# A change to a kernel

A Trainium2 kernel in raw Bass. Each change is traced through the code before it is run; then its result is given, and at the end why.

## The inputs

From the reference program:

~~~python
kernel_name = 'mk_xattn_ffn_d1_seqx_r4_d2e700'
~~~

The reference program's inputs, by name, type and shape:

~~~text
x: float32 [4, 512, 256]
ctx_1024: float32 [4, 64, 256]
L0_xattn_Wq: float32 [256, 256]
L0_xattn_bq: float32 [256]
L0_xattn_Wk: float32 [256, 256]
L0_xattn_bk: float32 [256]
L0_xattn_Wv: float32 [256, 256]
L0_xattn_bv: float32 [256]
L0_xattn_We: float32 [256, 256]
L0_xattn_be: float32 [256]
L0_ffn_router_w: float32 [256, 8]
L0_ffn_router_b: float32 [8]
L0_ffn_expert_up: float32 [8, 1024, 256]
L0_ffn_expert_down: float32 [8, 256, 1024]
~~~

## The kernel

This version passes the check below. Parts that the changes do not touch are left out, as marked.

~~~python
from contextlib import ExitStack
import concourse.bass as bass
from concourse import mybir
from concourse.alu_op_type import AluOpType as ALU
F32 = mybir.dt.float32
F32R = mybir.dt.float32r
BF16 = mybir.dt.bfloat16
I32 = mybir.dt.int32
U32 = mybir.dt.uint32
ACT = mybir.ActivationFunctionType
AX_X = mybir.AxisListType.X
P = 128
B, L, D = 4, 512, 256
S, H, HE = 64, 16, 16
NE, FF, TOPK = 8, 1024, 2
T = B * L
LT = L // P
NTOK = T // P
KD = D // P
KF = FF // P
MINT = 2
NT = T * TOPK // P + MINT * (NE - TOPK)
NTAB = NT + 3
EPS = 1e-5
SCALE = HE ** -0.5
XROW = D + NE
COLS = NTOK
MAPC = NE * COLS + 32
_at = 0
CONST = {}
for _name, _n in (("ident", P), ("iota", P), ("upper", P), ("ones", P), ("head", 8), ("densel", 2 * 32),
                  ("tile", 1), ("tile2", 1), ("step", COLS - 1), ("flip", NE), ("token", NTOK), ("spare", 1),
                  ("power", 16), ("expert", NE), ("sel", 8 * P), ("feat", KD * P)):
    CONST[_name] = (_at, _at + _n)
    _at += _n
NCONST = _at
EARLY = CONST["sel"][0]
def constants():
    import numpy as np
    c = np.zeros((P, NCONST), np.float32)
    p = np.arange(P)
    def part(name):
        a, b = CONST[name]
        return c[:, a:b]
    part("ident")[:] = np.eye(P)
    part("iota")[:] = np.arange(P)
    part("upper")[:] = p[:, None] < p[None, :]
    part("ones")[:] = 1
    part("head")[:] = p[:, None] // HE == np.arange(8)
    sel = part("sel").reshape(P, 8, P)
    feat = part("feat").reshape(P, KD, P)
    for r in range(32):
        for j in range(8):
            sel[r, j] = (r % H) == 2 * j + p // S
        head = 8 * (r // 2 % 2) + 2 * (r // 4 % 4) + r % 2
        for k in range(KD):
# ... lines 57 to 69 left out
def build(nc, x, ctx_t, ctx_t2, wq, wk, wv, we, bqk, bv, be, router_w, router_b, up, down, const, out, rows):
    with ExitStack() as ctx:
        def sb(name, shape, dt=F32):
            return ctx.enter_context(nc.sbuf_tensor(name, shape, dt))
        def ps(name, shape, dt=F32):
            return ctx.enter_context(nc.psum_tensor(name, shape, dt))
        def sem(name):
            return ctx.enter_context(nc.semaphore(name))
        cst = sb("cst", [P, NCONST])
        def c(name):
            a, b = CONST[name]
            return cst[:, a:b]
# ... lines 82 to 92 left out
        one_r = sb("one_r", [64, P], F32R)
        bias = sb("bias", [P, 2, KD])
        bv_b = sb("bv_b", [P, D])
        v_b = sb("v_b", [P, D])
        ctxT = sb("ctxT", [P, KD, B * S])
        ctxT2 = sb("ctxT2", [P, KD, B, 2 * S])
        kT_h, kT_l = sb("kT_h", [P, KD, B * S]), sb("kT_l", [P, KD, B * S])
        v_all = sb("v_all", [P, B, D])
        xall = sb("xall", [P, NTOK, D])
        stat1 = sb("stat1", [P, NTOK, 6])
        mv1 = sb("mv1", [P, NTOK, 2])
        var1 = sb("var1", [P, NTOK])
        rstd1 = sb("rstd1", [P, NTOK])
        xn = sb("xn", [P, LT, D])
        xnT_h, xnT_l = sb("xnT_h", [P, KD, L], F32R), sb("xnT_l", [P, KD, L], F32R)
        qk_h, qk_l = sb("qk_h", [P, 2, KD, L], F32R), sb("qk_l", [P, 2, KD, L], F32R)
        q_h, q_l = qk_h[:, 0, :, :], qk_l[:, 0, :, :]
        kbd_h, kbd_l = (part[:, 1, :, :].rearrange("p k (h s) -> p k h s", h=8) for part in (qk_h, qk_l))
        vbd = sb("vbd", [P, 8, 32])
        nmax = sb("nmax", [P, LT, H])
        nmx = sb("nmx", [P, LT, P])
        nmxT = sb("nmxT", [P, L], F32R)
        prob = sb("prob", [P, 4, L])
        wraw = prob
# ... lines 117 to 149 left out
        on = sb("on", [P, NE])
# ... lines 151 to 166 left out
        se = sb("se", [P, 4], I32)
        less_r, more_r = sb("less_r", [32, NE], F32R), sb("more_r", [32, NE], F32R)
        x_early = [part.rearrange("p (t n) -> p t n", t=2) for part in
                   (ctxT2[:, :, :, :].rearrange("p k b s -> p (k b s)")[:, 0:2 * XROW],
                    v_all[:, :, :].rearrange("p b n -> p (b n)")[:, 0:2 * XROW])]
        h_early = prob[:, :, :].rearrange("p i l -> p (i l)")
        he_h, he_l = (part[:, :, :, :].rearrange("p a k l -> p (a k l)") for part in (qk_h, qk_l))
        raw = xall[:, :, :].rearrange("p t d -> p (t d)")
        hbuf = raw01[:, 0, :]
        y = [x2T[:, n, :, :].rearrange("p k l -> p (k l)") for n in (0, 2)]
        osb = x2T[:, 1, :, :].rearrange("p k l -> p (k l)")
        xT_h, xT_l = xnT_h[:, 0, 0:D], xnT_l[:, 0, 0:D]
        hT_h = q_h[:, :, :].rearrange("p k l -> p (k l)")
        hT_l = q_l[:, :, :].rearrange("p k l -> p (k l)")
        bankM = ps("bankM", [P, 512])
        bankA = ps("bankA", [P, 2, 512])
        bankB0 = ps("bankB0", [P, 512])
        bankB1 = ps("bankB1", [P, 512])
        bankC = ps("bankC", [P, 3, 512])
        bankB = [bankB0, bankB1]
# ... lines 187 to 196 left out
        a_const, a_wsplit, a_k, a_v, a_xT, a_q, a_nmT, a_exp = (
            sem(n) for n in "a_const a_wsplit a_k a_v a_xT a_q a_nmT a_exp".split())
# ... lines 199 to 202 left out
        v_wsplit, v_k, v_stat1, v_var1, v_xn, v_xT, v_q, v_max = (
            sem(n) for n in "v_wsplit v_k v_stat1 v_var1 v_xn v_xT v_q v_max".split())
# ... lines 205 to 214 left out
        g_zero, g_kbd, g_vbd, g_rstd1, g_rstd2, g_rw, v_one, v_w01 = (
            sem(n) for n in "g_zero g_kbd g_vbd g_rstd1 g_rstd2 g_rw v_one v_w01".split())
        g_gi, g_si, a_be, v_be, g_vb = (
            sem(n) for n in "g_gi g_si a_be v_be g_vb".split())
        p_kv, p_xT, p_q, p_s, p_nmT, p_sT, p_av, p_denT = (
            sem(n) for n in "p_kv p_xT p_q p_s p_nmT p_sT p_av p_denT".split())
        p_rdT, p_bc, p_proj, p_x2T, p_lg, p_pos, p_map, p_lgT = (
            sem(n) for n in "p_rdT p_bc p_proj p_x2T p_lg p_pos p_map p_lgT".split())
        p_fin, p_tab, p_fxT, p_fhT, p_up, p_dn = (
            sem(n) for n in "p_fin p_tab p_fxT p_fhT p_up p_dn".split())
        block = ctx.enter_context(nc.Block())
        @block.sync
        def _(sp):
            x_t = x.rearrange("(t p) d -> p t d", p=P)
            sp.dma_start(xall[:, 0:LT, :], x_t[:, 0:LT, :]).then_inc(d_x0, 16)
            sp.dma_start(cst[:, 0:EARLY], const[:, 0:EARLY]).then_inc(d_const, 16)
            def rows_of(a):
                return a.rearrange("(k p) n -> p k n", p=P)
            def raw_w(n):
                return wraw[:, n, :].rearrange("p (k n) -> p k n", k=KD)
            sp.dma_start(raw_w(1), rows_of(wk)).then_inc(d_k, 16)
            sp.dma_start(ctxT[:, :, :], rows_of(ctx_t)).then_inc(d_k, 16)
            sp.dma_start(bias[:, :, :], bqk.rearrange("p (j k) -> p j k", k=KD)).then_inc(d_k, 16)
            sp.dma_start(raw_w(0), rows_of(wq)).then_inc(d_q, 16)
            sp.dma_start(xall[:, LT:NTOK, :], x_t[:, LT:NTOK, :]).then_inc(d_x, 16)
            sp.dma_start(raw_w(2), rows_of(wv)).then_inc(d_v, 16)
            sp.dma_start(ctxT2[:, :, :, :].rearrange("p k b s -> p k (b s)"), rows_of(ctx_t2)).then_inc(d_v, 16)
            sp.dma_start(raw_w(3), rows_of(we)).then_inc(d_we, 16)
            sp.dma_start(cst[:, EARLY:NCONST], const[:, EARLY:NCONST]).then_inc(d_sel, 16)
            sp.wait_ge(g_rw, 1)
            sp.dma_start(rw[:, :, 0:NE], rows_of(router_w)).then_inc(d_w, 16)
            sp.dma_start(bv_b[:, :], bv.rearrange("(a n) -> a n", a=1).broadcast_to([P, D])).then_inc(d_w, 16)
            sp.dma_start(be_b[:, :], be.rearrange("(a n) -> a n", a=1).broadcast_to([64, D])).then_inc(d_w, 16)
            sp.dma_start(rb[:, :], router_b.rearrange("(a n) -> a n", a=1).broadcast_to([P, NE])).then_inc(d_w, 16)
            sp.wait_ge(g_zero, 2)
            zeros = zero_r[:, :].bitcast(F32)
            zeros_d = zeros.rearrange("p (a n) -> p a n", a=1).broadcast_to([P, KD, P])
            sp.dma_start(rows[T:T + P, 0:D].rearrange("p (a n) -> p a n", a=KD), zeros_d).then_inc(d_zero, 16)
            sp.dma_start(rows[T:T + P, D:XROW], zeros[:, 0:NE]).then_inc(d_zero, 16)
            sp.dma_start(rows[T - L:T, :].rearrange("(p t) (a n) -> p (t a) n", p=P, n=88),
                         zeros[:, 0:88].rearrange("p (a n) -> p a n", a=1).broadcast_to([P, 3 * LT, 88])).then_inc(d_zero, 16)
            sp.dma_start(out[T:T + P, :].rearrange("p (a n) -> p a n", a=KD), zeros_d).then_inc(d_zero, 16)
            def load01(i):
                if not (isinstance(i, int) and i == 0):
                    sp.wait_ge(v_w01, 2 * i)
                sp.dma_start(raw01[:, 0, :], up[bass.ds(i, 1)].rearrange("a p n -> (a p) n")).then_inc(d_raw01, 16)
                sp.dma_start(raw01[:, 1, :], down[bass.ds(i, 1)].rearrange("a p n -> (a p) n")).then_inc(d_raw01, 16)
            def store(g):
                sp.wait_ge(v_x1, 2 * g + 2)
                sp.dma_start(out[bass.ds(g * L, L), :].rearrange("(t p) d -> p t d", p=P),
                             xall[:, bass.ds(g * LT, LT), :]).then_inc(d_x1, 16)
                sp.wait_ge(v_comb, g + 1)
                if isinstance(g, int) and g == B - 1:
                    for e in range(2):
                        sp.wait_ge(d_early[e], 32)
                sp.dma_start(rows[bass.ds(g * L, L), :].rearrange("(t p) d -> p t d", p=P),
                             xr[:, :, :]).then_inc(d_rows, 16)
            load01(0)
            with sp.Fori(1, B) as i:
                load01(i)
                store(i - 1)
            store(B - 1)
            sp.wait_ge(d_x1, 16 * B)
            for e in range(2, NE):
                for q in range(8):
                    if e > 2 and q % 2 == 0:
                        sp.wait_ge(v_wlo, 8 + 4 * (e - 3) + q // 2 + 1)
                    src = (up if q < 4 else down)[2 * e + q // 2 % 2]
                    sp.dma_start(raw[:, q * 512:(q + 1) * 512], src[:, (q % 2) * 512:(q % 2 + 1) * 512])\
                        .then_inc(d_rawu if q < 4 else d_rawd, 16)
        @block.gpsimd
        def _(pool):
# ... lines 287 to 291 left out
            g.memset(rdm[:, :, :], 0.0).then_inc(g_zero, 1)
            def rstd(out_, var_, n):
                return g.tensor_tensor(out_, var_, c("power")[:, 0:n], ALU.pow)
            def halves_rstd2(b):
                for n in range(2):
                    pool.wait_ge(v_var2, 2 * b + n + 1)
                    rstd(rstd2[:, 2 * n:2 * n + 2], var2[:, 2 * n:2 * n + 2], 2).then_inc(g_rstd2, 1)
            def key_blocks(b):
                pool.wait_ge(a_k, 2)
                pool.wait_ge(v_k, 2)
                if not (isinstance(b, int) and b == 0):
                    pool.wait_ge(p_sT, 8 * b)
                for part, src in ((kbd_h, kT_h), (kbd_l, kT_l)):
                    for k in range(KD):
                        cols = src[:, k, bass.ds(b * S, S)].rearrange("p (a s) -> p a s", a=1)
                        g.tensor_tensor(part[:, k, :, :], cols.broadcast_to([P, 8, S]),
                                        c("head").rearrange("p (h a) -> p h a", a=1).broadcast_to([P, 8, S]),
                                        ALU.mult).then_inc(g_kbd, 1)
            def value_blocks(b):
                pool.wait_ge(a_v, 2)
                if not (isinstance(b, int) and b == 0):
                    pool.wait_ge(p_av, 16 * b)
                g.tensor_tensor(v_b[:, :], v_all[:, bass.ds(b, 1), :].rearrange("p a n -> p (a n)"), bv_b[:, :], ALU.add)\
                    .then_inc(g_vb, 1)
                pool.wait_ge(g_vb, b + 1)
                g.tensor_tensor(vbd[:, :, :].rearrange("p j (h e) -> p j h e", h=2),
                                v_b[:, :].rearrange("p (j h e) -> p j h e", h=2, e=HE),
                                c("densel")[:, 0:2].rearrange("p (a h b) -> p a h b", a=1, b=1)
                                .broadcast_to([P, 8, 2, HE]), ALU.mult).then_inc(g_vbd, 1)
            pool.wait_ge(d_const, 16)
            pool.wait_ge(v_var1, 1)
# ... lines 323 to 329 left out
            def settle():
                g.tensor_tensor(prime[0:1, 2:3], prime[0:1, 3:4], prime[0:1, 3:4], ALU.add)
# ... lines 332 to 344 left out
            def add_early(e, t):
                pool.wait_ge(a_ye, 2 * e + t + 1)
                if e or t:
                    pool.wait_ge(d_add, 32 * e + 16 * t)
                g.indirect_dma_start(out, bass.IndirectOffsetOnAxis(se[:, 2 * e + t:2 * e + t + 1], 0),
                                     xn[:, 2 * e + t, :], None,
                                     bounds_check=T + P - 1, compute_op=ALU.add).then_inc(d_add, 16)
# ... lines 352 to 355 left out
            pool.wait_ge(d_rows, 16 * B)
            def gather(t, ring, nth, col=None):
                if col is None:
                    col = pool.value_load(tcol_i[:, bass.ds(t, 1)], min_val=0, max_val=MAPC - 1)
# ... lines 360 to 369 left out
            def add(t, n):
                col = pool.value_load(tcol_i[:, bass.ds(t, 1)], min_val=0, max_val=MAPC - 1)
                g.tensor_copy(idx_s[:, n:n + 1], slot[:, bass.ds(col, 1)]).then_inc(g_si, 1)
                pool.wait_ge(g_si, t + 1)
                pool.wait_ge(d_add, 16 * t + 64)
                pool.wait_ge(v_y, t + 1)
                settle()
                g.indirect_dma_start(out, bass.IndirectOffsetOnAxis(idx_s[:, n:n + 1], 0), y[n], None,
                                     bounds_check=T + P - 1, compute_op=ALU.add).then_inc(d_add, 16)
# ... lines 379 to 402 left out
        def _(act):
            a = nc.scalar
            def attention_constants():
                act.wait_ge(d_const, 16)
                a.activation(upper_bf[:, :], c("upper"), ACT.Identity).then_inc(a_const, 1)
                a.activation(ones_bf[:, :], c("ones"), ACT.Identity).then_inc(a_const, 1)
                act.wait_ge(d_sel, 16)
                a.activation(sel_r[:, :, :], c("sel").rearrange("p (j n) -> p j n", j=8), ACT.Identity)\
                    .then_inc(a_const, 1)
                a.activation(feat_r[:, :, :], c("feat").rearrange("p (j n) -> p j n", j=KD), ACT.Identity)\
                    .then_inc(a_const, 1)
            def weight_high(part, n):
                a.activation(part[:, :, :], wraw[:, n, :].rearrange("p (k n) -> p k n", k=KD), ACT.Identity)\
                    .then_inc(a_wsplit, 1)
            def keys():
                for k in range(KD):
                    act.wait_ge(p_kv, k + 1)
                    act.wait_ge(d_k, 48)
                    a.activation(kT_h[:, k, :].bitcast(F32R), bankC[:, k, 0:B * S], ACT.Identity, bias=bias[:, 1, k:k + 1])\
                        .then_inc(a_k, 1)
            def values(n):
                act.wait_ge(p_kv, 3 + n)
                a.activation(v_all[:, 2 * n:2 * n + 2, :].rearrange("p b d -> p (b d)"), bankA[:, n, :], ACT.Identity)\
                    .then_inc(a_v, 1)
            def x_high(b, n):
                bank = bankA[:, 1, :] if isinstance(b, int) and b == 0 and n else bankB1
                act.wait_ge(p_xT, 2 * b + n + 1)
                a.activation(xnT_h[:, :, n * 256:(n + 1) * 256].rearrange("p k (t l) -> p t k l", t=2),
                     bank[:, :].rearrange("p (t k l) -> p t k l", t=2, k=KD), ACT.Identity).then_inc(a_xT, 1)
            def q_high(b):
                for n, k in enumerate((1, 0)):
                    act.wait_ge(p_q, KD * b + n + 1)
                    a.activation(q_h[:, k, :], bankB[k][:, :], ACT.Identity, bias=bias[:, 0, k:k + 1])\
                        .then_inc(a_q, 1)
            def max_turn(b):
                act.wait_ge(p_nmT, b + 1)
                a.activation(nmxT[:, :], bankC[:, 2, :], ACT.Identity).then_inc(a_nmT, 1)
            def exps(b, js):
                for j in js:
                    act.wait_ge(p_sT, 8 * b + j + 1)
                    if j >= 4:
                        act.wait_ge(p_av, 16 * b + 2 * (j - 3))
                    elif not (isinstance(b, int) and b == 0):
                        act.wait_ge(p_av, 16 * b)
                    a.activation(prob[:, j % 4, :], bankC[:, j % 3, :], ACT.Exp, scale=SCALE).then_inc(a_exp, 1)
            def den_copy(b):
                act.wait_ge(p_av, 16 * b + 16)
                a.activation(den[:, :], bankB0[:, :], ACT.Identity).then_inc(a_den, 1)
            def av_copy(b, k):
                act.wait_ge(p_av, 16 * b + 8 * k + 8)
                a.activation(av[:, k, :], bankA[:, k, :], ACT.Identity).then_inc(a_av, 1)
            def rden_turn(b):
                act.wait_ge(p_rdT, b + 1)
                a.activation(rdT[:, :], bankA[:, 1, :], ACT.Identity).then_inc(a_rdT, 1)
            def att_high(b):
                for k in range(KD):
                    act.wait_ge(v_att, KD * b + k + 1)
                    a.activation(at_h[:, k, :], av[:, k, :], ACT.Identity).then_inc(a_at, 1)
            def x2_turn(b):
                for n in range(2):
                    act.wait_ge(p_x2T, 2 * b + n + 1)
                    a.activation(x2T[:, 2 * n:2 * n + 2, :, :].rearrange("p t k l -> p (t k l)"), bankA[:, n, :], ACT.Identity)\
                        .then_inc(a_x2T, 1)
            def logit_copy(b):
                act.wait_ge(p_lg, b + 1)
                a.activation(lgT[:, :], bankB0[:, 0:P], ACT.Identity).then_inc(a_lgT, 1)
            def router_exp(b):
                act.wait_ge(v_lg, 3 * b + 3)
                a.activation(ex[:, :, :], lgs[:, :, :], ACT.Exp).then_inc(a_ex, 1)
            def high01(i):
                act.wait_ge(d_raw01, 32 * (i + 1))
                a.activation(up_flat[:, 0, bass.ds(i, 1), :], raw01[:, 0:1, :], ACT.Identity).then_inc(a_w01, 1)
                a.activation(dn_flat[:, bass.ds(4 * i, 4), 0, :], raw01[:, 1, :].rearrange("p (c n) -> p c n", c=4), ACT.Identity)\
                    .then_inc(a_w01, 1)
            up_flat = up_w[:, :, :, :, :].rearrange("p h b k n -> p h (b k) n")
            dn_flat = dn_w[:, :, :, :, :].rearrange("p b k h n -> p (b k) h n")
            keys()
            act.wait_ge(d_q, 16)
            weight_high(wq_h, 0)
            x_high(0, 0)
            x_high(0, 1)
            q_high(0)
            values(0)
            attention_constants()
            act.wait_ge(d_we, 16)
            weight_high(we_h, 3)
            act.wait_ge(d_w, 64)
            a.activation(be_r[:, :], be_b[:, :], ACT.Identity).then_inc(a_be, 1)
            high01(0)
            values(1)
# ... lines 493 to 520 left out
            def x_high_early(e, bank):
                act.wait_ge(p_xe, e + 1)
                a.activation(xnT_h[:, e, :], bank, ACT.Identity).then_inc(a_xe, 1)
            def gelu_early(e, b):
                act.wait_ge(p_ue, 4 * e + b + 1)
                o = slice(b * 512, (b + 1) * 512)
                a.activation(he_h[:, o], bankC[:, b % 2, :], ACT.Gelu)
                a.activation(h_early[:, o], bankC[:, b % 2, :], ACT.Gelu).then_inc(a_ge, 1)
            def result_early(e):
                act.wait_ge(p_de, e + 1)
                for t in range(2):
                    a.activation(xn[:, 2 * e + t, :], bankC[:, 2, t * D:(t + 1) * D], ACT.Identity,
                                 scale=x_early[e][:, t, D + e:D + e + 1]).then_inc(a_ye, 1)
# ... lines 534 to 545 left out
            result_early(1)
            a.activation(prime[:, 0:1], c("ones")[:, 0:1], ACT.Gelu).then_inc(a_whi, 8)
            def x_high_f(t):
                act.wait_ge(p_fxT, t + 1)
                a.activation(xT_h, bankA[:, 0, 0:D], ACT.Identity).then_inc(a_fxT, 1)
            def h_high(t):
                for n in range(2):
                    act.wait_ge(p_fhT, 2 * t + n + 1)
                    a.activation(hT_h[:, n * 512:(n + 1) * 512], bankB[n][:, :], ACT.Identity).then_inc(a_fhT, 1)
            def gelu(t, n):
                act.wait_ge(p_up, 2 * t + n + 1)
                a.activation(hbuf[:, n * 512:(n + 1) * 512], bankC[:, n, :], ACT.Gelu).then_inc(a_gelu, 1)
            def low_part(t):
                act.wait_ge(p_dn, t + 1)
                act.wait_ge(v_gate, t + 1)
                a.activation(osb, bankC[:, 2, D:2 * D], ACT.Identity, scale=gate[:, bass.ds(t, 1)]).then_inc(a_osb, 1)
# ... lines 562 to 579 left out
            def tile(t):
                gelu(t, 0)
                x_high_f(t + 1)
                gelu(t, 1)
                split = act.value_load(split_i[:, bass.ds(t, 1)], min_val=2, max_val=127)
                sp_e, other, nraw = split // 16, 1 - split % 2, split // 2 % 8
                weights_high(sp_e, other, nraw, 0)
                low_part(t - 1)
                h_high(t)
                weights_high(sp_e, other, nraw, 1)
# ... lines 590 to 601 left out
        def _(dve):
# ... lines 603 to 611 left out
            def settle(n):
                v.memset(prime[:, n:n + 1], 0.0)
            def stats1(t0, n, tiles_per):
                for k in range(n):
                    v.bn_stats(stat1[:, t0 + k, :], xall[:, t0 + k, :]).then_inc(v_stat1, 1)
            def aggr1(t0, n, base):
                for k in range(n):
                    dve.wait_ge(v_stat1, base + k + 1)
                    v.bn_aggr(mv1[:, t0 + k, :], stat1[:, t0 + k, :]).then_inc(v_stat1, 1)
                dve.wait_ge(v_stat1, base + 2 * n)
                v.tensor_scalar(var1[:, t0:t0 + n], mv1[:, t0:t0 + n, 1], EPS, None, ALU.add).then_inc(v_var1, 1)
            def norm1(b):
                if isinstance(b, int) and b == 0:
                    dve.wait_ge(g_rstd1, 1)
                else:
                    dve.wait_ge(g_rstd1, 2)
                    dve.wait_ge(p_xT, 2 * b)
                for k in range(LT):
                    tt = b * LT + k
                    v.tensor_scalar(xn[:, k, :], xall[:, bass.ds(tt, 1), :].rearrange("p a d -> p (a d)"),
                                        mv1[:, bass.ds(tt, 1), 0], rstd1[:, bass.ds(tt, 1)],
                                        ALU.subtract, ALU.mult).then_inc(v_xn, 1)
            def x_low(b, n):
                bank = bankA[:, 1, :] if isinstance(b, int) and b == 0 and n else bankB1
                dve.wait_ge(a_xT, 2 * b + n + 1)
                o = slice(n * 256, (n + 1) * 256)
                v.tensor_tensor(xnT_l[:, :, o].rearrange("p k (t l) -> p t k l", t=2),
                                    bank[:, :].rearrange("p (t k l) -> p t k l", t=2, k=KD),
                                    xnT_h[:, :, o].bitcast(F32).rearrange("p k (t l) -> p t k l", t=2),
                                    ALU.subtract).then_inc(v_xT, 1)
            def q_low(b):
                for n, k in enumerate((1, 0)):
                    dve.wait_ge(a_q, KD * b + n + 1)
                    v.scalar_tensor_tensor(out=q_l[:, k, :], in0=bankB[k][:, :], scalar=bias[:, 0, k:k + 1],
                                               in1=q_h[:, k, :].bitcast(F32), op0=ALU.add, op1=ALU.subtract)\
                                                   .then_inc(v_q, 1)
            def maxima(b, t):
                for k in range(KD):
                    n = KD * t + k
                    dve.wait_ge(p_s, 8 * b + n + 1)
                    v.tensor_reduce(nmax[:, t, 8 * k:8 * k + 8],
                                        bankC[:, n % 3, :].rearrange("p (h s) -> p h s", h=8), AX_X, ALU.max,
                                        negate=True).then_inc(v_max, 1)
            def max_split(b):
                dve.wait_ge(v_max, 8 * b + 8)
                v.tensor_copy(nmx[:, :, 0:H].bitcast(F32R), nmax[:, :, :]).then_inc(v_nmh, 1)
                dve.wait_ge(v_nmh, b + 1)
                v.tensor_tensor(nmx[:, :, H:2 * H].bitcast(F32R), nmax[:, :, :], nmx[:, :, 0:H], ALU.subtract)\
                    .then_inc(v_nml, 1)
            def rden_split(b):
# ... lines 662 to 668 left out
                dve.wait_ge(v_rdh, b + 1)
                v.tensor_tensor(lo.bitcast(F32R), rden[:, :, :, :], hi, ALU.subtract).then_inc(v_rdl, 1)
            def att(b):
                for k in range(KD):
                    dve.wait_ge(a_av, KD * b + k + 1)
                    dve.wait_ge(p_bc, KD * b + k + 1)
                    v.tensor_tensor(av[:, k, :], bankA[:, k, :], av[:, k, :], ALU.mult).then_inc(v_att, 1)
            def att_low(b):
                for k in range(KD):
                    dve.wait_ge(a_at, KD * b + k + 1)
                    v.tensor_tensor(at_l[:, k, :], av[:, k, :], at_h[:, k, :].bitcast(F32), ALU.subtract)\
                        .then_inc(v_at, 1)
            def low01(i):
                dve.wait_ge(d_raw01, 32 * (i + 1))
                dve.wait_ge(a_w01, 2 * (i + 1))
                v.tensor_tensor(up_flat[:, 1, bass.ds(i, 1), :], raw01[:, 0:1, :],
                                up_flat[:, 0, bass.ds(i, 1), :].bitcast(F32), ALU.subtract).then_inc(v_w01, 1)
                v.tensor_tensor(dn_flat[:, bass.ds(4 * i, 4), 1, :],
                                raw01[:, 1, :].rearrange("p (c n) -> p c n", c=4),
                                dn_flat[:, bass.ds(4 * i, 4), 0, :].bitcast(F32), ALU.subtract).then_inc(v_w01, 1)
            up_flat = up_w[:, :, :, :, :].rearrange("p h b k n -> p h (b k) n")
            dn_flat = dn_w[:, :, :, :, :].rearrange("p b k h n -> p (b k) h n")
            def residual_norm2(b):
# ... lines 692 to 710 left out
                for k in range(LT):
                    dve.wait_ge(g_rstd2, 2 * b + k // 2 + 1)
                    v.tensor_scalar(xr[:, k, 0:D], xall[:, bass.ds(b * LT + k, 1), :].rearrange("p a d -> p (a d)"),
                                    mv2[:, k, 0:1], rstd2[:, k:k + 1], ALU.subtract, ALU.mult).then_inc(v_xn2, 1)
            def bc3(ap, n):
                return ap.rearrange("p (q a) -> p q a", a=1).broadcast_to([P, ap.shape[1], n])
            def logits(b):
                dve.wait_ge(p_lgT, b + 1)
                v.tensor_tensor(lg[:, :, :], bankB0[:, P:2 * P].rearrange("p (t e) -> p t e", t=LT)[:, :, 0:NE],
                                    rb[:, :].rearrange("p (a e) -> p a e", a=1).broadcast_to([P, LT, NE]), ALU.add)\
                                        .then_inc(v_lg, 1)
                dve.wait_ge(v_lg, 3 * b + 1)
                v.tensor_reduce(lmax[:, :], lg[:, :, :], AX_X, ALU.max, negate=True).then_inc(v_lg, 1)
                dve.wait_ge(v_lg, 3 * b + 2)
                v.tensor_tensor(lgs[:, :, :], lg[:, :, :], bc3(lmax[:, :], NE), ALU.add).then_inc(v_lg, 1)
# ... lines 726 to 752 left out
            def count(b):
                v.tensor_reduce(mtot[:, :], msum[:, :, :].rearrange("p t e -> p e t"), AX_X, ALU.add)\
                    .then_inc(v_mtot, 1)
                dve.wait_ge(v_mtot, b + 1)
                dve.wait_ge(p_pos, b + 1)
                v.tensor_tensor(seen[:, :], seen[:, :], mtot[:, :], ALU.add).then_inc(v_seen, 1)
                dve.wait_ge(v_seen, 2 * b + 3)
                v.tensor_copy(seen_bf[:, :], seen[:, :]).then_inc(v_seen, 1)
            def ranks(b, counts):
                dve.wait_ge(p_pos, b + 1)
                v.tensor_tensor(pk[:, :, :, :], mk[:, :, :, :],
                                    counts[:, 0:LT * NE].rearrange("p (a t e) -> p a t e", a=1, t=LT)
                                    .broadcast_to([P, TOPK, LT, NE]), ALU.mult).then_inc(v_pos, 1)
                dve.wait_ge(v_pos, 4 * b + 1)
                v.tensor_reduce(rank[:, :], pk[:, :, :, :].rearrange("p k t e -> p (k t) e"), AX_X, ALU.add)\
# ... lines 768 to 783 left out
                v.tensor_tensor(val[:, :].rearrange("p (k t) -> p k t", k=TOPK), tok,
                                    lrow[:, :].rearrange("p (k t) -> p k t", k=TOPK), ALU.subtract).then_inc(v_key, 1)
            def puts(b, half):
                dve.wait_ge(v_key, 3 * b + 3)
                for q in range(4 * half, 4 * half + 4):
                    dve.wait_ge(p_map, 8 * b + max(q - 3, 0) + 1)
                    v.tensor_scalar(hot[:, q % 4, :], c("iota"), lrow[:, q:q + 1], None, ALU.is_equal)\
                        .then_inc(v_hot, 1)
                    v.tensor_scalar(put[:, q % 4, :], c("iota"), key[:, q:q + 1], val[:, q:q + 1],
                                        ALU.is_equal, ALU.mult).then_inc(v_put, 1)
            dve.wait_ge(d_x0, 16)
            stats1(0, LT, LT)
            aggr1(0, LT, 0)
            norm1(0)
            for k in range(KD):
                dve.wait_ge(a_k, k + 1)
                v.scalar_tensor_tensor(out=kT_l[:, k, :].bitcast(F32R), in0=bankC[:, k, 0:B * S],
                                       scalar=bias[:, 1, k:k + 1], in1=kT_h[:, k, :],
                                       op0=ALU.add, op1=ALU.subtract).then_inc(v_k, 1)
            def weight_low(low, high, n):
                v.tensor_tensor(low[:, :, :], wraw[:, n, :].rearrange("p (k n) -> p k n", k=KD),
                                high[:, :, :].bitcast(F32), ALU.subtract).then_inc(v_wsplit, 1)
            dve.wait_ge(a_wsplit, 1)
            weight_low(wq_l, wq_h, 0)
            x_low(0, 0)
# ... lines 809 to 857 left out
            def x_low_early(e, bank):
                dve.wait_ge(a_xe, e + 1)
                v.tensor_tensor(xnT_l[:, e, :], bank, xnT_h[:, e, :].bitcast(F32), ALU.subtract).then_inc(v_xe, 1)
            def h_low_early(e, b):
                dve.wait_ge(a_ge, 4 * e + b + 1)
                o = slice(b * 512, (b + 1) * 512)
                v.tensor_tensor(he_l[:, o], h_early[:, o], he_h[:, o].bitcast(F32), ALU.subtract).then_inc(v_he, 1)
            dve.wait_ge(p_map, 8 * (B - 1) + 1)
            v.tensor_scalar(se[:, :].rearrange("p (e c) -> p e c", e=2),
# ... lines 867 to 893 left out
            v.tensor_scalar(slot[:, NE * COLS:MAPC], c("iota")[:, 0:32], 0.0, c("spare"), ALU.mult, ALU.add)\
# ... lines 895 to 902 left out
            v.tensor_tensor_scan(tend[:, :], c("ones")[:, 0:NE], ntile[:, :], 0.0, ALU.mult, ALU.add)\
# ... lines 904 to 950 left out
            def x_low_f(t, ring, nth):
                e = 0 if isinstance(t, int) and t < MINT else dve.value_load(te_i[:, bass.ds(t, 1)], min_val=0, max_val=NE - 1)
                dve.wait_ge(d_gather[ring], 16 * (nth + 1))
                v.tensor_copy(gate[:, bass.ds(t, 1)], xr[:, ring, bass.ds(D + e, 1)]).then_inc(v_gate, 1)
                dve.wait_ge(a_fxT, t + 1)
                v.tensor_tensor(xT_l, bankA[:, 0, 0:D], xT_h.bitcast(F32), ALU.subtract).then_inc(v_fxT, 1)
            def h_low(t):
                for n in range(2):
                    dve.wait_ge(a_fhT, 2 * t + n + 1)
                    o = slice(n * 512, (n + 1) * 512)
                    v.tensor_tensor(hT_l[:, o], bankB[n][:, :], hT_h[:, o].bitcast(F32), ALU.subtract)\
                        .then_inc(v_fhT, 1)
            def result(t, n):
                dve.wait_ge(a_osb, t + 1)
                if not (isinstance(t, int) and t == 0):
                    dve.wait_ge(d_add, 16 * (t - 1) + 64)
                v.scalar_tensor_tensor(out=y[n], in0=bankC[:, 2, 0:D], scalar=gate[:, bass.ds(t, 1)],
                                           in1=osb, op0=ALU.mult, op1=ALU.add).then_inc(v_y, 1)
# ... lines 969 to 991 left out
            def tile(t, ring, nth):
                x_low_f(t + 1, ring, nth)
                split = dve.value_load(split_i[:, bass.ds(t, 1)], min_val=2, max_val=127)
                sp_e, other = split // 16, 1 - split % 2
                weights_low(sp_e, other, 0)
                result(t - 1, ring)
                h_low(t)
                weights_low(sp_e, other, 1)
# ... lines 1000 to 1011 left out
        def _(pe):
            mm = nc.tensor.matmul
            ident = c("ident")
            def three(out_, left_h, left_l, right_h, right_l, first, last):
                mm(out_, left_h, right_h, start=first, stop=False)
                mm(out_, left_h, right_l, start=False, stop=False)
                return mm(out_, left_l, right_h, start=False, stop=last)
            def keys():
                pe.wait_ge(d_k, 48)
                for k in range(KD):
                    for d in range(KD):
                        last = mm(bankC[:, k, 0:B * S], wraw[:, 1, d * D + k * P:d * D + (k + 1) * P], ctxT[:, d, :],
                                  start=(d == 0), stop=(d == KD - 1))
                    last.then_inc(p_kv, 1)
            def values_of_two(n):
                pe.wait_ge(d_v, 32)
                for h in range(2):
                    for d in range(KD):
                        last = mm(bankA[:, n, h * D:(h + 1) * D], ctxT2[:, d, 2 * n + h, :],
                                  wraw[:, 2, d * D:(d + 1) * D], start=(d == 0), stop=(d == KD - 1))
                last.then_inc(p_kv, 1)
# ... lines 1033 to 1053 left out
                    last.then_inc(p_q, 1)
            def scores(b, t):
                for k in range(KD):
                    n = KD * t + k
                    if n == 0:
                        pe.wait_ge(v_q, KD * b + 2)
                        pe.wait_ge(g_kbd, 4 * b + 4)
                    if n >= 3:
                        pe.wait_ge(v_max, 8 * b + n - 2)
                    o = slice(t * P, (t + 1) * P)
                    three(bankC[:, n % 3, :], q_h[:, k, o], q_l[:, k, o],
                          kbd_h[:, k, :, :].rearrange("p h s -> p (h s)"), kbd_l[:, k, :, :].rearrange("p h s -> p (h s)"),
                          True, True).then_inc(p_s, 1)
            def max_turn(b):
                pe.wait_ge(v_nml, b + 1)
                for t in range(LT):
                    last = nc.tensor.transpose(bankC[:, 2, t * P:(t + 1) * P], nmx[:, t, :], ident)
                last.then_inc(p_nmT, 1)
            def scores_turned(b, js):
                for j in js:
                    k, i = j // 4, j % 4
                    if j == 0:
                        pe.wait_ge(a_nmT, b + 1)
                        pe.wait_ge(a_const, 4)
                    if j >= 3:
                        pe.wait_ge(a_exp, 8 * b + j - 2)
                    kh = kbd_h[:, k, 2 * i:2 * i + 2, :].rearrange("p h s -> p (h s)")
                    kl = kbd_l[:, k, 2 * i:2 * i + 2, :].rearrange("p h s -> p (h s)")
                    three(bankC[:, j % 3, :], kh, kl, q_h[:, k, :], q_l[:, k, :], True, False)
                    mm(bankC[:, j % 3, :], sel_r[:, j, :], nmxT[:, :], start=False, stop=True).then_inc(p_sT, 1)
            def values(b, js):
                for j in js:
                    k, i = j // 4, j % 4
                    if j == 0:
                        pe.wait_ge(g_vbd, b + 1)
                        if not (isinstance(b, int) and b == 0):
                            pe.wait_ge(v_lg, 3 * (b - 1) + 1)
                    pe.wait_ge(a_exp, 8 * b + j + 1)
                    o = slice(32 * i, 32 * i + 32)
                    mm(bankA[o, k, :], vbd[:, j, :], prob[:, i, :], start=True, stop=True).then_inc(p_av, 1)
                    mm(bankB0[o, :], c("densel")[:, 32 * k:32 * k + 32], prob[:, i, :], start=(k == 0),
                       stop=(k == 1), skip_group_check=True).then_inc(p_av, 1)
            def den_turn(b):
                pe.wait_ge(a_den, b + 1)
                pe.wait_ge(a_av, KD * b + 1)
                for t in range(LT):
                    last = nc.tensor.transpose(bankA[:, 0, t * P:(t + 1) * P], den[:, t * P:(t + 1) * P], ident)
                last.then_inc(p_denT, 1)
            def rden_turn(b):
                pe.wait_ge(v_rdl, b + 1)
                pe.wait_ge(a_av, KD * b + 2)
                for t in range(LT):
                    last = nc.tensor.transpose(bankA[:, 1, t * P:(t + 1) * P], rdm[:, t, :], ident)
                last.then_inc(p_rdT, 1)
            def spread(b):
                pe.wait_ge(a_rdT, b + 1)
                pe.wait_ge(a_av, KD * b + 2)
                for k in range(KD):
                    mm(bankA[:, k, :], feat_r[:, k, :], rdT[:, :], start=True, stop=True).then_inc(p_bc, 1)
            def project_out(b):
                pe.wait_ge(v_be, 1)
# ... lines 1115 to 1125 left out
            def x2_turn(b):
                for n in range(2):
                    for t in range(2):
                        pe.wait_ge(v_xn2, LT * b + 2 * n + t + 1)
                        for k in range(KD):
                            o = (t * KD + k) * P
                            last = nc.tensor.transpose(bankA[:, n, o:o + P], xr[:, 2 * n + t, k * P:(k + 1) * P], ident)
                    last.then_inc(p_x2T, 1)
            def logits(b):
                pe.wait_ge(v_x1, 2 * b + 2)
                for k in range(KD):
                    for t in range(LT):
                        pe.wait_ge(a_x2T, 2 * b + t // 2 + 1)
                        last = mm(bankB0[32 * t:32 * t + 32, 0:P], rw[:, k, :], x2T[:, t, k, :],
                                  start=(k == 0), stop=(k == KD - 1), skip_group_check=True)
                last.then_inc(p_lg, 1)
            def logits_turn(b):
                pe.wait_ge(a_lgT, b + 1)
                nc.tensor.transpose(bankB0[:, P:2 * P], lgT[:, :], ident).then_inc(p_lgT, 1)
            def positions(b, counts):
                pe.wait_ge(v_mbf, b + 1)
# ... lines 1147 to 1167 left out
            def slots(b, half):
                for q in range(4 * half, 4 * half + 4):
                    pe.wait_ge(v_hot, 8 * b + q + 1)
                    pe.wait_ge(v_put, 8 * b + q + 1)
                    mm(bankM[:, 0:P], hot[:, q % 4, :], put[:, q % 4, :], start=False, stop=False,
                       skip_group_check=True).then_inc(p_map, 1)
# ... lines 1174 to 1225 left out
            def x_turn_early(e, bank):
                pe.wait_ge(d_early[e], 32)
                for k in range(KD):
                    for t in range(2):
                        o = (2 * k + t) * P
                        last = nc.tensor.transpose(bank[:, o:o + P], x_early[e][:, t, k * P:(k + 1) * P], ident)
                last.then_inc(p_xe, 1)
# ... lines 1233 to 1287 left out
            def x_turn_f(t, ring, nth):
                pe.wait_ge(d_gather[ring], 16 * (nth + 1))
                for k in range(KD):
                    last = nc.tensor.transpose(bankA[:, 0, k * P:(k + 1) * P], xr[:, ring, k * P:(k + 1) * P], ident)
                last.then_inc(p_fxT, 1)
            def h_turn(t):
                for n in range(2):
                    pe.wait_ge(a_gelu, 2 * t + n + 1)
                    for m in range(4):
                        o = (4 * n + m) * P
                        last = nc.tensor.transpose(bankB[n][:, m * P:(m + 1) * P], hbuf[:, o:o + P], ident)
                    last.then_inc(p_fhT, 1)
# ... lines 1300 to 1310 left out
            def down_product(t, par):
                for m in range(KF):
                    if m % 4 == 0:
                        pe.wait_ge(v_fhT, 2 * t + m // 4 + 1)
                    o = slice(m * P, (m + 1) * P)
                    wd = dn_w[:, bass.ds(par, 1), m, :, :].rearrange("p a h n -> p (a h n)")
                    mm(bankC[:, 2, :], hT_h[:, o], wd, start=(m == 0), stop=False)
                    last = mm(bankC[:, 2, 0:D], hT_l[:, o], wd[:, 0:D], start=False, stop=(m == KF - 1))
                last.then_inc(p_dn, 1)
# ... lines 1320 to 1330 left out
            def tile(t, ring, nth):
                word = pe.value_load(w_i[:, bass.ds(t + 1, 1)], min_val=0, max_val=4 * NE - 1)
                x_turn_f(t + 1, ring, nth)
                down_product(t - 1, word % 2)
                h_turn(t)
                return word
            def next_up(t, word):
                pe.wait_ge(v_wlo, 4 * (word // 4) + 4)
                up_product(t, word // 2 % 2)
            def last_down(t):
                par = pe.value_load(tpar_i[:, bass.ds(t, 1)], min_val=0, max_val=1)
                down_product(t, par)
# ... lines 1343 to 1358 left out
def kernel(**inputs):
# ... lines 1360 to 1380 left out
    args = [nc.dram_tensor(k, v_.shape, mybir.dt.from_np(v_.dtype), kind="ExternalInput").ap()
            for k, v_ in arrays.items()]
    out = nc.dram_tensor("out", (T + P, D), F32, kind="ExternalOutput").ap()
    rows = nc.dram_tensor("rows", (T + P, XROW), F32, kind="Internal").ap()
# ... lines 1385 to 1388 left out
~~~

## The check

Each version is built for the chip and then run in the instruction-level simulator with its race detector on. The run must end, and the outputs must be finite and agree with the reference within bounds. A version can fail by a data race, a semaphore race, a deadlock, NaN or inf, wrong values, a read of memory that it has not written, or a refusal by the build. The simulator fills memory that was never written with NaN and refuses most reads of bytes that still belong to an earlier tile. The race detector takes semaphore waits and drains, with what follows from them, as order. Queue order serves between TensorE's matmuls and transposes, except in the row-tile case below; on another engine it does not order a compute instruction's write after an earlier compute instruction's read, whatever the distance. It also counts as data races, when nothing orders them, two engines on one PSUM bank and 32-partition quadrant, reads included; two matmuls from different row tiles of one tiling mode into one bank and quadrant; and two Pool instructions in which different Q7 cores both read or both write the same 16 partitions, the cores being counted from each operand's start partition. A wait on an engine's compute instruction covers its earlier compute instructions. Most reads of SBUF or PSUM bytes last written under another tensor's name are refused, padding included.

## Change 1, to the kernel above

~~~diff
--- before.py
+++ after.py
@@ -46,7 +46,7 @@
     part("iota")[:] = np.arange(P)
     part("upper")[:] = p[:, None] < p[None, :]
     part("ones")[:] = 1
-    part("head")[:] = p[:, None] // HE == np.arange(8)
+    part("head")[:, 0:4] = p[:, None] % 64 // HE == np.arange(4)
     sel = part("sel").reshape(P, 8, P)
     feat = part("feat").reshape(P, KD, P)
     for r in range(32):
@@ -96,7 +96,7 @@
         v_b = sb("v_b", [P, D])
         ctxT = sb("ctxT", [P, KD, B * S])
         ctxT2 = sb("ctxT2", [P, KD, B, 2 * S])
-        kT_h, kT_l = sb("kT_h", [P, KD, B * S]), sb("kT_l", [P, KD, B * S])
+        kT_h, kT_l = sb("kT_h", [P, 4, B * S]), sb("kT_l", [P, KD, B * S])
         v_all = sb("v_all", [P, B, D])
         xall = sb("xall", [P, NTOK, D])
         stat1 = sb("stat1", [P, NTOK, 6])
@@ -105,9 +105,10 @@
         rstd1 = sb("rstd1", [P, NTOK])
         xn = sb("xn", [P, LT, D])
         xnT_h, xnT_l = sb("xnT_h", [P, KD, L], F32R), sb("xnT_l", [P, KD, L], F32R)
-        qk_h, qk_l = sb("qk_h", [P, 2, KD, L], F32R), sb("qk_l", [P, 2, KD, L], F32R)
-        q_h, q_l = qk_h[:, 0, :, :], qk_l[:, 0, :, :]
-        kbd_h, kbd_l = (part[:, 1, :, :].rearrange("p k (h s) -> p k h s", h=8) for part in (qk_h, qk_l))
+        qk_h, qk_l = sb("qk_h", [P, 4, L], F32R), sb("qk_l", [P, 4, L], F32R)
+        qs = qk_h
+        ks = qk_l[:, 0:2, :].rearrange("p a (k h s) -> p (a k) h s", k=2, h=4)
+        kl = qk_l[:, 2, :].rearrange("p (k h s) -> p k h s", k=2, h=4)
         vbd = sb("vbd", [P, 8, 32])
         nmax = sb("nmax", [P, LT, H])
         nmx = sb("nmx", [P, LT, P])
@@ -170,14 +171,14 @@
                    (ctxT2[:, :, :, :].rearrange("p k b s -> p (k b s)")[:, 0:2 * XROW],
                     v_all[:, :, :].rearrange("p b n -> p (b n)")[:, 0:2 * XROW])]
         h_early = prob[:, :, :].rearrange("p i l -> p (i l)")
-        he_h, he_l = (part[:, :, :, :].rearrange("p a k l -> p (a k l)") for part in (qk_h, qk_l))
+        he_h, he_l = (part[:, :, :].rearrange("p a l -> p (a l)") for part in (qk_h, qk_l))
         raw = xall[:, :, :].rearrange("p t d -> p (t d)")
         hbuf = raw01[:, 0, :]
         y = [x2T[:, n, :, :].rearrange("p k l -> p (k l)") for n in (0, 2)]
         osb = x2T[:, 1, :, :].rearrange("p k l -> p (k l)")
         xT_h, xT_l = xnT_h[:, 0, 0:D], xnT_l[:, 0, 0:D]
-        hT_h = q_h[:, :, :].rearrange("p k l -> p (k l)")
-        hT_l = q_l[:, :, :].rearrange("p k l -> p (k l)")
+        hT_h = qk_h[:, 0:2, :].rearrange("p k l -> p (k l)")
+        hT_l = qk_l[:, 0:2, :].rearrange("p k l -> p (k l)")
         bankM = ps("bankM", [P, 512])
         bankA = ps("bankA", [P, 2, 512])
         bankB0 = ps("bankB0", [P, 512])
@@ -222,6 +223,7 @@
             sem(n) for n in "p_rdT p_bc p_proj p_x2T p_lg p_pos p_map p_lgT".split())
         p_fin, p_tab, p_fxT, p_fhT, p_up, p_dn = (
             sem(n) for n in "p_fin p_tab p_fxT p_fhT p_up p_dn".split())
+        LOW, HIGH = slice(0, 64), slice(64, P)
         block = ctx.enter_context(nc.Block())
         @block.sync
         def _(sp):
@@ -297,15 +299,16 @@
                     pool.wait_ge(v_var2, 2 * b + n + 1)
                     rstd(rstd2[:, 2 * n:2 * n + 2], var2[:, 2 * n:2 * n + 2], 2).then_inc(g_rstd2, 1)
             def key_blocks(b):
-                pool.wait_ge(a_k, 2)
-                pool.wait_ge(v_k, 2)
+                pool.wait_ge(a_k, 8)
+                pool.wait_ge(v_k, 4)
                 if not (isinstance(b, int) and b == 0):
                     pool.wait_ge(p_sT, 8 * b)
-                for part, src in ((kbd_h, kT_h), (kbd_l, kT_l)):
-                    for k in range(KD):
-                        cols = src[:, k, bass.ds(b * S, S)].rearrange("p (a s) -> p a s", a=1)
-                        g.tensor_tensor(part[:, k, :, :], cols.broadcast_to([P, 8, S]),
-                                        c("head").rearrange("p (h a) -> p h a", a=1).broadcast_to([P, 8, S]),
+                mask = c("head")[:, 0:4].rearrange("p (h a) -> p h a", a=1)
+                for k in range(KD):
+                    for src, dst in ((kT_h[:, 2 * k, :], ks[:, 2 * k]), (kT_h[:, 2 * k + 1, :], ks[:, 2 * k + 1]),
+                                     (kT_l[:, k, :], kl[:, k])):
+                        cols = src[:, bass.ds(b * S, S)].rearrange("p (a s) -> p a s", a=1)
+                        g.tensor_tensor(dst, cols.broadcast_to([P, 4, S]), mask.broadcast_to([P, 4, S]),
                                         ALU.mult).then_inc(g_kbd, 1)
             def value_blocks(b):
                 pool.wait_ge(a_v, 2)
@@ -418,8 +421,15 @@
                 for k in range(KD):
                     act.wait_ge(p_kv, k + 1)
                     act.wait_ge(d_k, 48)
-                    a.activation(kT_h[:, k, :].bitcast(F32R), bankC[:, k, 0:B * S], ACT.Identity, bias=bias[:, 1, k:k + 1])\
-                        .then_inc(a_k, 1)
+                    for half, rows in enumerate((LOW, HIGH)):
+                        a.activation(kT_h[rows, 2 * k + half, :].bitcast(F32R), bankC[rows, k, 0:B * S], ACT.Identity,
+                                     bias=bias[rows, 1, k:k + 1]).then_inc(a_k, 1)
+            def keys_twice():
+                for k in range(KD):
+                    for half, (rows, others) in enumerate(((LOW, HIGH), (HIGH, LOW))):
+                        act.wait_ge(a_k, 2 * k + half + 1)
+                        a.activation(kT_h[others, 2 * k + half, :].bitcast(F32R), kT_h[rows, 2 * k + half, :], ACT.Identity)\
+                            .then_inc(a_k, 1)
             def values(n):
                 act.wait_ge(p_kv, 3 + n)
                 a.activation(v_all[:, 2 * n:2 * n + 2, :].rearrange("p b d -> p (b d)"), bankA[:, n, :], ACT.Identity)\
@@ -432,7 +442,8 @@
             def q_high(b):
                 for n, k in enumerate((1, 0)):
                     act.wait_ge(p_q, KD * b + n + 1)
-                    a.activation(q_h[:, k, :], bankB[k][:, :], ACT.Identity, bias=bias[:, 0, k:k + 1])\
+                    a.activation(qs[LOW, 2 * k, :], bankB[k][LOW, :], ACT.Identity, bias=bias[LOW, 0, k:k + 1])
+                    a.activation(qs[HIGH, 2 * k + 1, :], bankB[k][HIGH, :], ACT.Identity, bias=bias[HIGH, 0, k:k + 1])\
                         .then_inc(a_q, 1)
             def max_turn(b):
                 act.wait_ge(p_nmT, b + 1)
@@ -481,6 +492,7 @@
             weight_high(wq_h, 0)
             x_high(0, 0)
             x_high(0, 1)
+            keys_twice()
             q_high(0)
             values(0)
             attention_constants()
@@ -642,9 +654,11 @@
             def q_low(b):
                 for n, k in enumerate((1, 0)):
                     dve.wait_ge(a_q, KD * b + n + 1)
-                    v.scalar_tensor_tensor(out=q_l[:, k, :], in0=bankB[k][:, :], scalar=bias[:, 0, k:k + 1],
-                                               in1=q_h[:, k, :].bitcast(F32), op0=ALU.add, op1=ALU.subtract)\
-                                                   .then_inc(v_q, 1)
+                    v.scalar_tensor_tensor(out=qs[HIGH, 2 * k, :], in0=bankB[k][LOW, :], scalar=bias[LOW, 0, k:k + 1],
+                                           in1=qs[LOW, 2 * k, :].bitcast(F32), op0=ALU.add, op1=ALU.subtract)
+                    v.scalar_tensor_tensor(out=qs[LOW, 2 * k + 1, :], in0=bankB[k][HIGH, :], scalar=bias[HIGH, 0, k:k + 1],
+                                           in1=qs[HIGH, 2 * k + 1, :].bitcast(F32), op0=ALU.add, op1=ALU.subtract)\
+                                               .then_inc(v_q, 1)
             def maxima(b, t):
                 for k in range(KD):
                     n = KD * t + k
@@ -796,10 +810,11 @@
             aggr1(0, LT, 0)
             norm1(0)
             for k in range(KD):
-                dve.wait_ge(a_k, k + 1)
-                v.scalar_tensor_tensor(out=kT_l[:, k, :].bitcast(F32R), in0=bankC[:, k, 0:B * S],
-                                       scalar=bias[:, 1, k:k + 1], in1=kT_h[:, k, :],
-                                       op0=ALU.add, op1=ALU.subtract).then_inc(v_k, 1)
+                for half, rows in enumerate((LOW, HIGH)):
+                    dve.wait_ge(a_k, 2 * k + half + 1)
+                    v.scalar_tensor_tensor(out=kT_l[rows, k, :].bitcast(F32R), in0=bankC[rows, k, 0:B * S],
+                                           scalar=bias[rows, 1, k:k + 1], in1=kT_h[rows, 2 * k + half, :],
+                                           op0=ALU.add, op1=ALU.subtract).then_inc(v_k, 1)
             def weight_low(low, high, n):
                 v.tensor_tensor(low[:, :, :], wraw[:, n, :].rearrange("p (k n) -> p k n", k=KD),
                                 high[:, :, :].bitcast(F32), ALU.subtract).then_inc(v_wsplit, 1)
@@ -1057,13 +1072,17 @@
                     n = KD * t + k
                     if n == 0:
                         pe.wait_ge(v_q, KD * b + 2)
-                        pe.wait_ge(g_kbd, 4 * b + 4)
+                        pe.wait_ge(g_kbd, 6 * b + 6)
                     if n >= 3:
                         pe.wait_ge(v_max, 8 * b + n - 2)
                     o = slice(t * P, (t + 1) * P)
-                    three(bankC[:, n % 3, :], q_h[:, k, o], q_l[:, k, o],
-                          kbd_h[:, k, :, :].rearrange("p h s -> p (h s)"), kbd_l[:, k, :, :].rearrange("p h s -> p (h s)"),
-                          True, True).then_inc(p_s, 1)
+                    for half, rows in enumerate((LOW, HIGH)):
+                        out_ = bankC[:, n % 3, half * 4 * S:(half + 1) * 4 * S]
+                        mm(out_, qs[:, 2 * k + half, o], ks[:, 2 * k + half, :, :].rearrange("p h s -> p (h s)"),
+                           start=True, stop=False)
+                        last = mm(out_, qs[rows, 2 * k + half, o], kl[rows, k, :, :].rearrange("p h s -> p (h s)"),
+                                  start=False, stop=True)
+                    last.then_inc(p_s, 1)
             def max_turn(b):
                 pe.wait_ge(v_nml, b + 1)
                 for t in range(LT):
@@ -1077,9 +1096,12 @@
                         pe.wait_ge(a_const, 4)
                     if j >= 3:
                         pe.wait_ge(a_exp, 8 * b + j - 2)
-                    kh = kbd_h[:, k, 2 * i:2 * i + 2, :].rearrange("p h s -> p (h s)")
-                    kl = kbd_l[:, k, 2 * i:2 * i + 2, :].rearrange("p h s -> p (h s)")
-                    three(bankC[:, j % 3, :], kh, kl, q_h[:, k, :], q_l[:, k, :], True, False)
+                    half, heads = i // 2, slice(2 * (i % 2), 2 * (i % 2) + 2)
+                    rows = (LOW, HIGH)[half]
+                    mm(bankC[:, j % 3, :], ks[:, 2 * k + half, heads, :].rearrange("p h s -> p (h s)"),
+                       qs[:, 2 * k + half, :], start=True, stop=False)
+                    mm(bankC[:, j % 3, :], kl[rows, k, heads, :].rearrange("p h s -> p (h s)"),
+                       qs[rows, 2 * k + half, :], start=False, stop=False)
                     mm(bankC[:, j % 3, :], sel_r[:, j, :], nmxT[:, :], start=False, stop=True).then_inc(p_sT, 1)
             def values(b, js):
                 for j in js:
~~~

### Trace

1. The diff, in order.
- `constants`: mask `head` columns 0:4 become `p % 64 // HE == 0..3`; columns 4:8 stay zero.
- `kT_h`: from [P, 2, 256] to [P, 4, 256], 2 KiB more per partition.
- `qk_h`, `qk_l`: same bytes, shape [P, 4, 512]. `qs` is all of `qk_h`; `ks` is `qk_l` slots 0 and 1 as [P, 4, 4, 64]; `kl` is `qk_l` slot 2 as [P, 2, 4, 64].
- `he_h`, `he_l`, `hT_h`, `hT_l`: the same byte ranges as before under new views.
- `LOW` and `HIGH` are partitions 0:64 and 64:128.
- Pool `key_blocks`: waits a_k 8 and v_k 4, six `g_kbd` increments per batch.
- ScalarE: `keys` in halves, new `keys_twice`, `q_high` in halves.
- VectorE: `q_low` and the `kT_l` loop in halves, output of `q_low` in the other half.
- TensorE: `scores` and `scores_turned` use one K=128 and one K=64 matmul; wait `g_kbd` 6b+6.

2. Views. 512 = 2·4·64, so `ks[:, 2k+half]` is 256 contiguous columns, and `kl` fills slot 2. Slot 3 of `qk_l` is no longer written in attention; its printed use is `he_l`, where `h_low_early` writes columns b·512 to (b+1)·512 before a product could need them. `hT_h` and `hT_l` are the former 1024 columns. In `scores_turned` the old local assignment `kl = ...` is removed, so `kl` resolves to the outer view. The name `rows` becomes local in `keys`, `keys_twice`, `scores`, `scores_turned` and the VectorE block; the DRAM `rows` appears in the printed SP code, which assigns no such local. The space total cannot be formed, because allocations are left out; the growth is 2 KiB.

3. Key arithmetic. `keys` increments a_k for (k, half) = (0,0), (0,1), (1,0), (1,1): values 1 to 4. `keys_twice` waits `2 * k + half + 1`, exactly the value of the write that it reads, then copies to `others`: values 5 to 8. These waits are on the engine's own ordered increments, so the read after write is ordered. Pool's `wait_ge(a_k, 8)` covers all eight. v_k reaches 4 by the VectorE loop. Can VectorE's read of `kT_h[rows, 2k+half]` meet the copy? The copy writes `others`, the other 64 partitions of that slot. No byte is shared.

4. PSUM in the key phase. VectorE reads `bankC[LOW, 0]` after a_k 1, while ScalarE may read `bankC[HIGH, 0]`. Is this a bank conflict? The PSUM page of the Trainium skill says that different quadrants of one bank may be accessed at once; LOW is quadrants 0 and 1, HIGH is 2 and 3. After a_k 2 VectorE reads HIGH of bank 0 and ScalarE is on bank 1 LOW; after a_k 3 it reads LOW of bank 1 with ScalarE on HIGH. Each pair is disjoint.

5. Does `keys_twice` block anything? ScalarE reaches it after `x_high(0, 1)`; its waits of 1 to 4 were met by `keys`. Only Pool's `key_blocks` waits for 8, and TensorE needs g_kbd at `scores(0, 0)`, after `q_high` input matmuls. No cycle is visible. Part of `batch`, `project_q` and `x_turn` is left out.

6. Query write. For n=0, k=1 ScalarE writes `qs[LOW, 2]` and `qs[HIGH, 3]`, the second with a_q. VectorE waits a_q 1; the wait covers the first activation too. It writes `qs[HIGH, 2]` from `bankB[1][LOW]` and `qs[LOW, 3]` from `bankB[1][HIGH]`. ScalarE meanwhile writes slots 0 and 1 from bank `bankB[0]`. Disjoint memory and banks. Only the second VectorE instruction carries v_q; the later one's completion covers the earlier.

7. Operands. In `q_low`, in0 is PSUM, in1 and the pointer scalar are SBUF at the same start partition (0 and 0, or 64 and 64); the output starts in another quadrant. The hang rule of the Trainium skill's VectorE page needs two SBUF tensor inputs in different quadrants, and there is one tensor input from SBUF. Starts 0 and 64 with 64 partitions stay in range. `keys_twice` moves partitions between input and output in the same way on ScalarE.

8. Reuse in the next batch. `q_high(b)` waits p_q `2b + n + 1`, as before, and that wait covers earlier TensorE instructions; `qs` occupies slots formerly split between q and key blocks. Are slots 2 and 3 of `qk_h` newly exposed to an older Pool write? Pool now writes only `qk_l`, so no. Slots 2 and 3 are read by the `scores_turned` matmuls of k=1, and slots 0 and 1 by those of k=0, the reads of `q_h[:, k, :]` in the old code. Whether project_q of batch b+1 follows them is in the omitted `batch`; the requirement on q is the one that `q_h[:, k, :]` already had. Pool's overwrite of `ks` and `kl` waits `p_sT, 8 * b`, the last reader.

9. Counts. Batch 0 gives g_kbd 6, wait 6; batch 2: 18, wait `6*2+6` = 18; batch 3: 24, wait 24. Agreed.

10. Values. Slot 2k: rows 0:64 hold the q high part of heads 0 to 3, rows 64:128 their low part; `ks[:, 2k]` holds k high in both halves, each masked by `p % 64 // 16`. The K=128 product is qh·kh + ql·kh. Slot 2k+1 is the mirror for heads 4 to 7. The K=64 product adds qh·kl with `kl[rows, k]`, whose rows match the same heads. The three terms equal the former `three`. The copy of an already rounded value keeps it. Column order in the bank is half·256 + h·64 + s, so `maxima` still sees eight heads in order. In `scores_turned`, i=3 gives half 1, heads 2:4, that is 6 and 7, as before.

11. Accumulation bits in `scores`. Half 0 starts on columns 0:256 and accumulates; half 1's `start=True` clears the bits of the whole bank. Is half 0 harmed? Its last matmul has been issued, and only bits are cleared, not data. Half 1 accumulates on 256:512 with bits set by its own start.

12. Row tiles. The K=64 matmuls sit at row tile 0 (LOW) and 64 (HIGH), both of a 64-row mode, writing all quadrants of `bankC[:, n % 3]`. Can they overlap? The issue order is full, LOW, full, HIGH. The full-array matmul of half 1 uses every row group and another tiling mode; queue order holds LOW before it and it before HIGH. The TensorE page says that matmuls start and end in program order. Between n and n+1 the bank changes and a full one comes first; for reuse of a bank the v_max wait intervenes. In `scores_turned` each bank has one row tile only, between two full matmuls, and j+3 waits a_exp. The PSUM page warns that different row tiles into one bank × quadrant raise a collision, so this stays the thinnest point, but no adjacent pair exists.

13. p_s rides on the HIGH matmul and covers LOW and both full ones. The readers `maxima` and `exps` keep their waits; p_sT still counts 8 per batch.

14. Weighing: no fault was found in the printed lines. The riskiest new access is the LOW and HIGH K=64 pair into one bank in `scores`; it is closed by the full K=128 `mm(out_, qs[:, 2 * k + half, o], ...)` between them. Lesser risks are an unseen use of `head`, a_k or v_k, and the 2 KiB of space. The forecast is a pass, with a row-tile data race as the main alternative.

Verdict before the run: it passes the check (chance of passing: 75 in 100).

### Result

The version failed with a data race.

~~~text
PsumBankConflict: PSUM bank conflict (core 0): PE WRITE(bankC) and the earlier PE WRITE(bankC) both use PSUM bank 5, partitions 0-31, and nothing orders them: the earlier instruction is PE instruction #31 and engine PE is only synchronized with PE instructions through #25. PSUM collision: two Tensor Engine matmuls from different row tiles (stationary operands at SBUF partitions 0 and 64, tiling mode 64x128) write the same PSUM bank quadrant (partitions 0-127 and 0-127) without ordering. The PE array runs different row tiles of one tiling mode concurrently; on trn2 this is NRT error 1004 (PSUM_COLLISION) at 4 or more fp32 columns per matmul and silently wrong sums at 1-2 columns.
Prior Instruction I-2744 :  PE Matmult out=[dt.float32@bankC_set:[[1536, 128], [1, 256]]] in=[dt.float32r@qk_l_set+1024:[[2048, 64], [1, 256]], dt.float32r@qk_h_set:[[2048, 64], [1, 128]]] start_tensor_calc=False stop_tensor_calc=True tile_size=(64, 128) tile_position=(0, 0) 
Current Instruction I-2746 :  PE Matmult out=[dt.float32@bankC_set+256:[[1536, 128], [1, 256]]] in=[dt.float32r@qk_l_set+132096:[[2048, 64], [1, 256]], dt.float32r@qk_h_set+131584:[[2048, 64], [1, 128]]] start_tensor_calc=False stop_tensor_calc=True tile_size=(64, 128) tile_position=(64, 0)  update:S[p_s]++1
~~~

## Trying a fix

The message pairs two K=64 matmuls of `scores` at k=0. The prior one, tile position (0, 0), reads `qk_h` at 0 and `kl` at 1024 and writes `bankC` columns 0:256. The current one, position (64, 0), reads 131584 = 64·2048 + 512, that is slot 1 of `qs[HIGH]`, and writes columns 256:512. Both use bank 5, since `bankM`, `bankA`, `bankB0` and `bankB1` take 0 to 4. The change's row slices `qs[rows, ...]` and `kl[rows, ...]` made these tiles. Step 12 relied on the full matmul between them, but queue order does not order row tiles. A completion wait must come before HIGH. `scores_turned` has one row tile per bank use, and its reuses follow `a_exp` or `a_nmT`, so only `scores` needs one.

~~~diff
--- before.py
+++ after.py
@@ -225,4 +225,5 @@
             sem(n) for n in "p_fin p_tab p_fxT p_fhT p_up p_dn".split())
         LOW, HIGH = slice(0, 64), slice(64, P)
+        p_lo = sem("p_lo")
         block = ctx.enter_context(nc.Block())
         @block.sync
@@ -1081,6 +1082,10 @@
                         mm(out_, qs[:, 2 * k + half, o], ks[:, 2 * k + half, :, :].rearrange("p h s -> p (h s)"),
                            start=True, stop=False)
+                        if half == 1:
+                            pe.wait_ge(p_lo, 8 * b + n + 1)
                         last = mm(out_, qs[rows, 2 * k + half, o], kl[rows, k, :, :].rearrange("p h s -> p (h s)"),
                                   start=False, stop=True)
+                        if half == 0:
+                            last.then_inc(p_lo, 1)
                     last.then_inc(p_s, 1)
             def max_turn(b):
~~~

The LOW matmul now signals its completion and HIGH waits for it. Each batch adds eight increments, so `8 * b + n + 1` counts exactly the current one, and the next increment is issued after the wait. The signal precedes the wait in one queue, so it cannot deadlock. Bank reuse stays behind `v_max`, `a_nmT`, `a_exp` or `g_kbd`. One more semaphore should fit. The main risk is a second fault hidden by this early stop, in left-out code. Chance of passing: 84 in 100.

The patched version passed the check.

The run confirms that a wait on `p_lo` between the two K=64 matmuls closes the reported race; the version was not run on a chip. The wait cures the fault and keeps the split of the change. It gives up any overlap of HIGH with a LOW matmul still in flight. That `8 * b + n + 1` counts exactly rests on the left-out caller issuing `scores` once per `t` in each batch, a guess that the pass bears out.

## Why change 1 failed

The check's text decides the case: queue order serves between TensorE's matmuls and transposes, "except in the row-tile case below", with no exception for a full-array matmul issued between. Before the change, `three` took `q_h`, `q_l`, `kbd_h` and `kbd_l` on all 128 partitions, so `scores` had no row tiles. For the chip, the PSUM page of the Trainium skill has different row tiles in one bank and quadrant collide; no chip run is shown here of a pair with a full-array matmul between, so whether this pair would collide there stays open.

The trace in hindsight. Step 12 went wrong. It had the exact pair and the rule, then closed it with "queue order holds LOW before it and it before HIGH" and "no adjacent pair exists". In-order start and end on TensorE, also cited there, does not help: the TensorE page has row tiles running concurrently while they start and end in program order. The patched version adds the missing wait and leaves the K=128 matmul where it was.

Step 14 repeated the false closure while naming the right pair. Step 12's claim that each bank in `scores_turned` sees a K=64 matmul from one row tile per use, with a wait on `a_exp` for j+3, agrees with the printed lines. The counts of steps 3 and 9 hold: a_k 8, v_k 4, g_kbd 6 per batch. Step 10's arithmetic is not contradicted.

To carry over. When a split makes matmuls from different row tiles of one tiling mode, here K=64 from partitions 0 and 64, write one PSUM bank and quadrant, look for a wait between them that covers the earlier one's completion; in this check a full-array matmul issued between them does not order them.
